# A change to a kernel

A Trainium2 kernel in raw Bass. Each change is traced through the code before it is run; then its result is given, and at the end why.

## The inputs

From the reference program:

~~~python
kernel_name = 'mk_decoder_preln_d1_seqx_r8_2b5367'
~~~

The reference program's inputs, by name, type and shape:

~~~text
x: float32 [16, 64, 512]
ctx_4096: float32 [16, 64, 512]
mask_1x1xSxS2_ff0: float32 [1, 1, 64, 64]
L0_xattn_Wq: float32 [4096, 512]
L0_xattn_Wk: float32 [1024, 512]
L0_xattn_Wv: float32 [1024, 512]
L0_xattn_Wo: float32 [512, 4096]
L0_xattn_q_norm_w: float32 [128]
L0_xattn_k_norm_w: float32 [128]
L0_ffn_gate_w: float32 [16, 512]
L0_ffn_bias: float32 [16]
L0_ffn_Wg: float32 [16, 256, 512]
L0_ffn_Wu: float32 [16, 256, 512]
L0_ffn_Wd: float32 [16, 512, 256]
L0_ffn_Sg: float32 [256, 512]
L0_ffn_Su: float32 [256, 512]
L0_ffn_Sd: float32 [512, 256]
~~~

## The kernel

This version passes the check below. Parts that the changes do not touch are left out, as marked.

~~~python
from contextlib import ExitStack
import concourse.bass as bass
# ... lines 3 to 8 stand in the diff
P = 128
B, S, D = 16, 64, 512
T = B * S
NT = T // P
KC = D // P
# ... lines 14 to 21 stand in the diff
HALF = D // 2
LG = 8
NJ = HALF // LG
# ... lines 25 to 31 stand in the diff
        def sem(name):
            return ctx.enter_context(nc.semaphore(name))
        ps = ctx.enter_context(nc.psum_tensor("ps", [P, 8, BANK], F32))
        ident = sb("ident", [P, P])
        swap = sb("swap", [P, P])
        blockmask = sb("blockmask", [P, 32])
        ones = sb("ones", [P, P], F16)
# ... lines 39 to 57 left out
        x_res = sb("x_res", [P, NT, D])
        ctx_hi = sb("ctx_hi", [P, KC, T], F16)
        ctx_lo = sb("ctx_lo", [P, KC, T], F16)
        hT_hi = sb("hT_hi", [P, KC, T], F16)
        hT_lo = sb("hT_lo", [P, KC, T], F16)
        reg_x = sb("reg_x", [P, 4096])
        reg_h = sb("reg_h", [P, 4096])
        reg_a = sb("reg_a", [P, 4096])
        reg_b = sb("reg_b", [P, 4096])
        reg_c = sb("reg_c", [P, 4096])
# ... lines 68 to 73 left out
        h_tok = reg_h[:, :].rearrange("p (t d) -> p t d", t=NT)
        def halves(region, n=2048):
# ... lines 76 to 82 left out
        wq_st = sb("wq_st", [P, KC, BANK])
        wq_hi = sb("wq_hi", [P, KC, BANK], F16)
        wq_lo = sb("wq_lo", [P, KC, BANK], F16)
        wkv_st = sb("wkv_st", [P, KC, 2 * HD])
        wkv_hi = sb("wkv_hi", [P, KC, 2 * HD], F16)
        wkv_lo = sb("wkv_lo", [P, KC, 2 * HD], F16)
        wo_st = sb("wo_st", [P, HG, D])
        wo_hi = sb("wo_hi", [P, HG, D], F16)
        wo_lo = sb("wo_lo", [P, HG, D], F16)
        sq32 = sb("sq32", [P, 2, BANK])
        k32 = sb("k32", [P, 2, BANK])
        ksq32 = sb("ksq32", [P, 2, BANK])
        ksq_hi = sb("ksq_hi", [P, 2, BANK], F16)
        ksq_lo = sb("ksq_lo", [P, 2, BANK], F16)
        rk = sb("rk", [P, 2, BANK])
        k_hi = sb("k_hi", [P, T], F16)
        k_lo = sb("k_lo", [P, T], F16)
        v_hi = sb("v_hi", [P, NT, HD], F16)
        v_lo = sb("v_lo", [P, NT, HD], F16)
        rq = sb("rq", [P, 32])
# ... lines 103 to 123 stand in the diff
        wgu_in, wd_in = sem("wgu_in"), sem("wd_in")
        zeroed, consts, dve_consts = sem("zeroed"), sem("consts"), sem("dve_consts")
        chain = sem("chain")
        ctx_hi_done, ctx_split = sem("ctx_hi_done"), sem("ctx_split")
        stats1, swapped, var_ready, lnvar_ready, rstd_ready = (
            sem("stats1"), sem("swapped"), sem("var_ready"), sem("lnvar_ready"), sem("rstd_ready"))
        h1_done, x_plus_h = sem("h1_done"), sem("x_plus_h")
        qT1_ps, qT1_done = sem("qT1_ps"), sem("qT1_done")
        gram, s1_shift, e1_done, p1_done = sem("gram"), sem("s1_shift"), sem("e1_done"), sem("p1_done")
        msg, x1_done, x1_moved = sem("msg"), sem("x1_done"), sem("x1_moved")
        h_done, hT_ps, hT_hi_done, hT_split = sem("h_done"), sem("hT_ps"), sem("hT_hi_done"), sem("hT_split")
# ... lines 135 to 140 left out
        q_hi_done, sq32_done, sq_hi_done, sq_split, q_split = (
# ... lines 142 to 151 left out
        ln_q, rq_done, ln_k, rk_done, o_added = (
            sem("ln_q"), sem("rq_done"), sem("ln_k"), sem("rk_done"), sem("o_added"))
        gate_hi_done, gate_split, logits, sig_exp, cw_done = (
            sem("gate_hi_done"), sem("gate_split"), sem("logits"), sem("sig_exp"), sem("cw_done"))
        wgu_hi_done, wgu_split, wd_hi_done, wd_split = (
            sem("wgu_hi_done"), sem("wgu_split"), sem("wd_hi_done"), sem("wd_split"))
# ... lines 158 to 163 stand in the diff
            xh_d = x_half.rearrange("p (n l) -> p n l", n=B)
            for j in range(4):
                sp.dma_start(xh[:, 4 * j:4 * j + 4, :], xh_d[:, 4 * j:4 * j + 4, :]).then_inc(x_in[j], 16)
            sp.dma_start(wq_st[:, :, :], wq[0]).then_inc(wq_in, 16)
            sp.dma_start(wkv_st[:, :, :], wkv[0]).then_inc(wkv_in, 16)
            sp.dma_start(wo_st[:, :, :], wo[0]).then_inc(wo_in, 16)
            x_pairs = xh.rearrange("p (t b) l -> p t b l", b=2)
            sp.wait_ge(x1_done, 8)
            for half in range(2):
                for b in range(2):
                    sp.dma_start(x_res[b * S:(b + 1) * S, :, half * HALF:(half + 1) * HALF],
                                 x_pairs[half * S:(half + 1) * S, :, b, :]).then_inc(x1_moved, 16)
            with sp.Fori(1, G) as g:
                sp.wait_ge(wq_split, g * KC)
                sp.dma_start(wq_st[:, :, :], wq[g]).then_inc(wq_in, 16)
                sp.wait_ge(wkv_split, g * 2)
                sp.dma_start(wkv_st[:, :, :], wkv[g]).then_inc(wkv_in, 16)
# ... lines 181 to 198 stand in the diff
            pool.memset(swap[:, :], 0.0).then_inc(zeroed, 1)
            pool.memset(blockmask[:, :], 0.0).then_inc(zeroed, 1)
            pool.memset(ones[:, :], 1.0).then_inc(consts, 1)
            pool.memset(eps_ln[:, :], EPS).then_inc(consts, 1)
            pool.memset(eps_q[:, :], 4096.0 * HD * EPS).then_inc(consts, 1)
            pool.wait_ge(zeroed, 3)
            pool.affine_select(out=ident[:, :], in_=ident[:, :], compare_op=ALU.not_equal, fill=1.0,
                               base=0, pattern=[[-1, P]], channel_multiplier=1).then_inc(consts, 1)
            pool.affine_select(out=swap[:, 0:64], in_=swap[:, 0:64], compare_op=ALU.not_equal, fill=1.0,
                               base=-64, pattern=[[-1, 64]], channel_multiplier=1).then_inc(consts, 1)
            pool.affine_select(out=swap[:, 64:128], in_=swap[:, 64:128], compare_op=ALU.not_equal, fill=1.0,
                               base=0, pattern=[[-1, 64]], channel_multiplier=1).then_inc(consts, 1)
            for q in range(4):
                rows = slice(32 * q, 32 * q + 32)
                pool.wait_ge(consts, 6 + 2 * q)
                pool.affine_select(out=blockmask[rows, 0:16], in_=blockmask[rows, 0:16], compare_op=ALU.is_ge,
                                   fill=NEG, base=15, pattern=[[0, 16]], channel_multiplier=-1).then_inc(consts, 1)
# ... lines 216 to 221 stand in the diff
                                   ALU.subtract).then_inc(ctx_split, 1)
            pool.wait_ge(h1_done, B)
            for j in range(4):
                n = slice(4 * j, 4 * j + 4)
# ... lines 226 to 260 left out
            pool.wait_ge(mask_in, 32)
            with pool.Fori(0, G - 2) as i:
# ... lines 263 to 275 stand in the diff
            act.dma_start(ctx_st, ctx_t.rearrange("p (k t) -> p k t", k=KC)).then_inc(ctx_in, 16)
            act.dma_start(mask_sb[0:S, :], mask).then_inc(mask_in, 16)
            act.dma_start(mask_sb[S:P, :], mask).then_inc(mask_in, 16)
            act.dma_start(norm_sb[:, :], qk_norm).then_inc(small_in, 16)
            act.dma_start(gate_st[:, :, :], gate_t.rearrange("p (k e) -> p k e", k=KC)).then_inc(small_in, 16)
# ... lines 281 to 293 left out
            def wkv_chunk(c):
                act.activation(wkv_hi[:, 2 * c:2 * c + 2, :], wkv_st[:, 2 * c:2 * c + 2, :], ACT.Copy,
                               scale=WS).then_inc(wkv_hi_done, 1)
# ... lines 297 to 414 left out
            with act.Fori(0, G - 2) as i:
                iteration(i, True, True, True)
            iteration(G - 2, True, True, False)
# ... lines 418 to 456 stand in the diff
            def then(ins):
# ... lines 458 to 463 stand in the diff
                    last = dve.bn_stats(bnst[:, n, :], xh[:, n, :])
                then(last)
            for n in range(B):
                last = dve.bn_aggr(mv[:, n, :], bnst[:, n, :])
            last.then_inc(stats1, 1)
# ... lines 469 to 639 left out
            with dve.Fori(0, G - 2) as i:
                iteration(i, True, True, True)
            iteration(G - 2, True, True, False)
            iteration(G - 1, True, False, False)
# ... lines 644 to 660 stand in the diff
            then(dve.tensor_tensor(score[:, :, :], score[:, :, :],
                                   bias_sb[:, :].unsqueeze(1).to_broadcast([P, NT, E]), ALU.add))
# ... lines 663 to 699 stand in the diff
                n = len(terms) * len(chunks)
                m = 0
                for c in chunks:
                    for lhsT, rhs in terms:
                        last = pe.matmul(dst, lhsT(c), rhs(c), start=(m == 0), stop=(m == n - 1))
                        m += 1
                return last
            def parts(lhs_hi, lhs_lo, rhs_hi, rhs_lo):
                return [(lhs_hi, rhs_hi), (lhs_hi, rhs_lo), (lhs_lo, rhs_hi)]
# ... lines 709 to 714 left out
            for jh in range(2):
                for half in range(2):
                    rows = slice(half * S, half * S + S)
# ... lines 718 to 886 left out
            with pe.Fori(1, G - 1) as i:
                iteration(i, True, True)
            iteration(G - 1, True, False)
            transpose_tokens(NT, 4)
            pe.wait_ge(gate_split, 1)
# ... lines 892 to 928 stand in the diff
    import numpy as np
    import concourse.bacc as bacc
    from concourse.bass_utils import run_bass_kernel_spmd
# ... lines 932 to 938 left out
    gu = np.concatenate([np.concatenate([Wg, Sg[None]]), np.concatenate([Wu, Su[None]])], axis=1)
    down = np.concatenate([Wd, Sd[None]])
    arrays = {
# ... lines 942 to 948 left out
        "gate_t": chunked(np.asarray(L0_ffn_gate_w)).reshape(P, KC * E),
        "bias": np.broadcast_to(np.asarray(L0_ffn_bias), (P, E)),
        "wgu": chunked(gu),
        "wd": chunked(down),
    }
# ... lines 954 to 960 stand in the diff
~~~

## The check

Each version is built for the chip and then run in the instruction-level simulator with its race detector on. The run must end, and the outputs must be finite and agree with the reference within bounds. A version can fail by a data race, a semaphore race, a deadlock, NaN or inf, wrong values, a read of memory that it has not written, or a refusal by the build. The simulator fills memory that was never written with NaN and refuses most reads of bytes that still belong to an earlier tile. The race detector takes semaphore waits and drains, with what follows from them, as order. Queue order serves between TensorE's matmuls and transposes, except in the row-tile case below; on another engine it does not order a compute instruction's write after an earlier compute instruction's read, whatever the distance. It also counts as data races, when nothing orders them, two engines on one PSUM bank and 32-partition quadrant, reads included; two matmuls from different row tiles of one tiling mode into one bank and quadrant; and two Pool instructions in which different Q7 cores both read or both write the same 16 partitions, the cores being counted from each operand's start partition. A wait on an engine's compute instruction covers its earlier compute instructions. Most reads of SBUF or PSUM bytes last written under another tensor's name are refused, padding included.

## Change 1, to the kernel above

~~~diff
--- before.py
+++ after.py
@@ -3,6 +3,7 @@
 from concourse import mybir
 F32 = mybir.dt.float32
 F16 = mybir.dt.float16
+I32 = mybir.dt.int32
 ALU = mybir.AluOpType
 ACT = mybir.ActivationFunctionType
 AX = mybir.AxisListType
@@ -14,8 +15,17 @@
 H, G, HD = 32, 8, 128
 HG = H // G
 E, I = 16, 256
-NE = E + 1
+TOPK = 4
+SHARED = E
 IC = I // P
+SW = 112
+TS = 2 * SW
+TILES = (T * TOPK + E * (TS - 1)) // TS
+NS = 2 * TILES
+NTK = NT * TOPK
+NJT = -(-T // TS)
+HI8 = 8
+HROW = D + E
 EPS = 1e-5
 WS = 64.0
 NEG = -1e30
@@ -25,7 +35,7 @@
 BANK = 512
 def ev(i, per, j):
     return i * per + (j + 1)
-def decoder_kernel(nc, x_half, ctx_t, mask, wq, wkv, wo, qk_norm, gate_t, bias, wgu, wd, out):
+def decoder_kernel(nc, x_half, ctx_t, mask, wq, wkv, wo, qk_norm, gate_t, bias, wgu, wd, h_rows, out):
     with ExitStack() as ctx:
         def sb(name, shape, dt=F32):
             return ctx.enter_context(nc.sbuf_tensor(name, shape, dt))
@@ -103,21 +113,70 @@
         rowmax = sb("rowmax", [P, 4, 8])
         rowsum = sb("rowsum", [P, 4, 8])
         rowinv = sb("rowinv", [P, 4, 8])
-        wgu_st = reg_c[:, 0:2048].rearrange("p (k n) -> p k n", k=KC)
-        wd_st = reg_c[:, 2048:3072].rearrange("p (k n) -> p k n", k=IC)
-        wgu_hi, wgu_lo = wq_hi, wq_lo
-        wd_hi = wkv_hi[:, :, :].rearrange("p k n -> p (k n)").rearrange("p (k n) -> p k n", k=IC)
-        wd_lo = wkv_lo[:, :, :].rearrange("p k n -> p (k n)").rearrange("p (k n) -> p k n", k=IC)
+        def flat(buf):
+            return buf[:, :, :].rearrange("p k n -> p (k n)")
+        wgu_st = [reg[:, 0:2048].rearrange("p (k n) -> p k n", k=KC) for reg in (reg_c, reg_x)]
+        wd_st = [reg[:, 2048:3072].rearrange("p (k n) -> p k n", k=IC) for reg in (reg_c, reg_x)]
+        wgu_hi, wgu_lo = (wq_hi, wo_hi), (wq_lo, wo_lo)
+        wd_hi = [w.rearrange("p (k n) -> p k n", k=IC) for w in (flat(wkv_hi), reg_x[:, 3072:3584].bitcast(F16))]
+        wd_lo = [w.rearrange("p (k n) -> p k n", k=IC) for w in (flat(wkv_lo), reg_x[:, 3584:4096].bitcast(F16))]
         z_hi = reg_a[:, 0:1024].bitcast(F16).rearrange("p (c t) -> p c t", c=IC)
         z_lo = reg_a[:, 1024:2048].bitcast(F16).rearrange("p (c t) -> p c t", c=IC)
         silu = reg_a[:, 2048:3072].rearrange("p (u n) -> p u n", u=2)
         z32 = reg_a[:, 3072:4096].rearrange("p (u n) -> p u n", u=2)
+        on_b = reg_b[:, 0:NTK * SW // 2].bitcast(F16).rearrange("p (c s) -> p c s", s=SW)
+        on_a = reg_b[:, 2048:2048 + NTK * NS // 2].bitcast(F16).rearrange("p (c s) -> p c s", s=NS)
+        on_tok = flat(wq_st)[:, 0:NTK * NS // 2].bitcast(F16).rearrange("p (c s) -> p c s", s=NS)
+        def pair(region, col, n, dt=F32):
+            words = n if dt == F32 else n // 2
+            return [region[:, col + i * words:col + (i + 1) * words].bitcast(dt) if dt != F32 else
+                    region[:, col + i * words:col + (i + 1) * words] for i in range(2)]
+        tz_hi = [w.rearrange("p (c s) -> p c s", c=IC) for w in pair(reg_b, 0, IC * TS, F16)]
+        tz_lo = [w.rearrange("p (c s) -> p c s", c=IC) for w in pair(reg_b, IC * TS, IC * TS, F16)]
+        tsilu, tz32 = (w.rearrange("p (c s) -> p c s", c=IC) for w in pair(reg_b, 2 * IC * TS, IC * TS))
+        h_slot = [w.rearrange("p (h d) -> p h d", h=2) for w in pair(reg_b, 4 * IC * TS, 2 * HROW)]
+        tT_hi = [w.rearrange("p (k s) -> p k s", k=KC) for w in pair(flat(k32), 0, KC * TS, F16)]
+        tT_lo = [w.rearrange("p (k s) -> p k s", k=KC) for w in pair(flat(ksq32), 0, KC * TS, F16)]
+        y = [w.rearrange("p (h d) -> p h d", h=2) for w in pair(reg_h, 0, 2 * D)]
         score = sb("score", [P, NT, E])
         left = sb("left", [P, NT, E])
         top8 = sb("top8", [P, NT, 8])
-        sel = sb("sel", [P, NT, E])
+        sel = sb("sel", [P, NT, E], F16)
         wsum = sb("wsum", [P, NT])
-        cw = sb("cw", [P, NT, NE])
+        cw = sb("cw", [P, NT, E])
+        below = sb("below", [P, P], F16)
+        row_no = sb("row_no", [P, 1])
+        count_up = sb("count_up", [P, P])
+        tile_steps = sb("tile_steps", [P, NJT])
+        hi_steps = sb("hi_steps", [P, HI8])
+        lo_steps = sb("lo_steps", [P, HI8 - 1])
+        tok_no = sb("tok_no", [P, NT])
+        dump_no = sb("dump_no", [P, NS])
+        before = sb("before", [P, E, E])
+        offs = sb("offs", [P, NT + 1, E])
+        tiles = sb("tiles", [P, E])
+        first_tile = sb("first_tile", [P, E])
+        past_tile = sb("past_tile", [P, E])
+        eid = sb("eid", [P, TILES])
+        eid_int = sb("eid_int", [P, TILES], I32)
+        def carve(buf, *widths):
+            ends = [sum(widths[:i]) for i in range(len(widths) + 1)]
+            return [flat(buf)[:, i:j] for i, j in zip(ends, ends[1:])]
+        tile_cmp, steps_cmp, key, key8 = carve(sq32, TILES * E, NTK * HI8, NT * E, NT * 8)
+        tile_cmp = tile_cmp.rearrange("p (n e) -> p n e", e=E)
+        steps_cmp = steps_cmp.rearrange("p (c j) -> p c j", j=HI8)
+        key = key.rearrange("p (t e) -> p t e", e=E)
+        key8 = key8.rearrange("p (t k) -> p t k", k=8)
+        need, is_eid, slot, slot_hi, slot_lo, slot_rest, slot_a, slot_b, dump, row_f = carve(
+            rk, E * NJT, TILES * E, NTK, NTK, NTK, NTK, NTK, NTK, NS, NS)
+        need = need.rearrange("p (e j) -> p e j", j=NJT)
+        is_eid = is_eid.rearrange("p (n e) -> p n e", e=E)
+        from_row = sb("from_row", [P, NS], I32)
+        to_row = sb("to_row", [P, NS], I32)
+        from_now = sb("from_now", [P, 2, 2], I32)
+        to_now = sb("to_now", [P, 2, 2], I32)
+        cw_cmp = sb("cw_cmp", [P, 2, 2, E])
+        cw_slot = sb("cw_slot", [P, 2, 2])
         x_in = [sem(f"x_in{j}") for j in range(4)]
         ctx_in, mask_in, small_in = sem("ctx_in"), sem("mask_in"), sem("small_in")
         wq_in, wkv_in, wo_in = sem("wq_in"), sem("wkv_in"), sem("wo_in")
@@ -158,6 +217,23 @@
         gu_ps, silu_done, z32_done, z_hi_done, z_split = (
             sem("gu_ps"), sem("silu_done"), sem("z32_done"), sem("z_hi_done"), sem("z_split"))
         d_ps, d_added, stored = sem("d_ps"), sem("d_added"), sem("stored")
+        numbers, tables, h_stored, cw_stored = sem("numbers"), sem("tables"), sem("h_stored"), sem("cw_stored")
+        sel_done, rank_ps, eid_done, onehots, slot_ps, rows_done = (
+            sem("sel_done"), sem("rank_ps"), sem("eid_done"), sem("onehots"), sem("slot_ps"), sem("rows_done"))
+        now, gathered, scattered = sem("now"), sem("gathered"), sem("scattered")
+        tT_ps, tT_hi_done, tT_split, cw_slot_done = sem("tT_ps"), sem("tT_hi_done"), sem("tT_split"), sem("cw_slot_done")
+        tgu_ps, tsilu_done, tz32_done, tz_hi_done, tz_split = (
+            sem("tgu_ps"), sem("tsilu_done"), sem("tz32_done"), sem("tz_hi_done"), sem("tz_split"))
+        cw_cmp_done = sem("cw_cmp_done")
+        td_ps, y_done = sem("td_ps"), sem("y_done")
+        def rounds(eng, step):
+            for r in range(1, 5):
+                step(r, r % 2, r)
+            with eng.Fori(2, TILES // 2 - 1) as m:
+                step(2 * m + 1, 1, 5)
+                step(2 * m + 2, 0, 6)
+            for r in (TILES - 1, TILES):
+                step(r, r % 2, r)
         block = ctx.enter_context(nc.Block())
         @block.sync
         def _(sp):
@@ -181,18 +257,40 @@
                 sp.wait_ge(wo_split, g * HG)
                 sp.dma_start(wo_st[:, :, :], wo[g]).then_inc(wo_in, 16)
             sp.wait_ge(ssq_q_ps, G)
-            sp.dma_start(wgu_st, wgu[0]).then_inc(wgu_in, 16)
-            sp.dma_start(wd_st, wd[0]).then_inc(wd_in, 16)
-            with sp.Fori(1, NE) as e:
-                sp.wait_ge(wgu_split, e * KC)
-                sp.dma_start(wgu_st, wgu[e]).then_inc(wgu_in, 16)
-                sp.wait_ge(wd_split, e * IC)
-                sp.dma_start(wd_st, wd[e]).then_inc(wd_in, 16)
-            out_t = out.rearrange("(t p) d -> p t d", p=P)
+            sp.dma_start(wgu_st[0], wgu[SHARED]).then_inc(wgu_in, 16)
+            sp.dma_start(wd_st[0], wd[SHARED]).then_inc(wd_in, 16)
+            rows = h_rows.rearrange("(t p) d -> p t d", p=P)
+            sp.wait_ge(h_done, 2 * NT)
+            sp.dma_start(rows[:, :, 0:D], h_tok).then_inc(h_stored, 16)
+            sp.wait_ge(cw_done, 1)
+            sp.dma_start(rows[:, :, D:HROW], cw[:, :, :]).then_inc(h_stored, 16)
+            def load_expert(n, par):
+                e = sp.value_load(eid_int[0:1, bass.ds(n, 1)], min_val=0, max_val=E - 1)
+                return (wgu[bass.ds(e, 1), :, :, :].rearrange("o p k n -> p (o k) n"),
+                        wd[bass.ds(e, 1), :, :, :].rearrange("o p k n -> p (o k) n"))
+            sp.wait_ge(eid_done, 1)
+            for r in (1, 2):
+                gu_src, d_src = load_expert(r - 1, r % 2)
+                if r == 2:
+                    sp.wait_ge(wgu_split, KC * (r - 1))
+                sp.dma_start(wgu_st[r % 2], gu_src).then_inc(wgu_in, 16)
+                if r == 2:
+                    sp.wait_ge(wd_split, IC * (r - 1))
+                sp.dma_start(wd_st[r % 2], d_src).then_inc(wd_in, 16)
             for t in range(NT):
-                sp.wait_ge(d_added, ev(NE - 1, NT, t))
-                sp.dma_start(out_t[:, t, :], x_res[:, t, :]).then_inc(stored, 16)
-            sp.wait_ge(stored, 16 * NT)
+                sp.wait_ge(d_added, t + 1)
+                sp.dma_start(out[t * P:(t + 1) * P, :], x_res[:, t, :]).then_inc(stored, 16)
+            for i in range(2):
+                sp.dma_start(out[T + i * SW:T + (i + 1) * SW, :], x_res[0:SW, i, :]).then_inc(stored, 16)
+            with sp.Fori(1, TILES // 2) as m:
+                for par in (1, 0):
+                    r = 2 * m + (1 if par else 2)
+                    gu_src, d_src = load_expert(r - 1, par)
+                    sp.wait_ge(wgu_split, (r - 1) * KC)
+                    sp.dma_start(wgu_st[par], gu_src).then_inc(wgu_in, 16)
+                    sp.wait_ge(wd_split, (r - 1) * IC)
+                    sp.dma_start(wd_st[par], d_src).then_inc(wd_in, 16)
+            sp.wait_ge(scattered, 2 * 16 * TILES)
         @block.gpsimd
         def _(pool):
             pool.memset(ident[:, :], 0.0).then_inc(zeroed, 1)
@@ -216,6 +314,21 @@
                 pool.wait_ge(consts, 7 + 2 * q)
                 pool.affine_select(out=blockmask[rows, 16:32], in_=blockmask[rows, 16:32], compare_op=ALU.is_ge,
                                    fill=NEG, base=-16, pattern=[[0, 16]], channel_multiplier=1).then_inc(consts, 1)
+            pool.wait_ge(consts, 14)
+            iotas = [0]
+            def iota(buf, pattern, base, per_row):
+                if iotas[0]:
+                    pool.wait_ge(numbers, iotas[0])
+                iotas[0] += 1
+                pool.iota(buf, pattern=pattern, base=base, channel_multiplier=per_row,
+                          allow_small_or_imprecise_dtypes=True).then_inc(numbers, 1)
+            iota(count_up[:, :], [[1, P]], 0, 0)
+            iota(row_no[:, :], [[1, 1]], 0, 1)
+            iota(tile_steps[:, :], [[TS, NJT]], 0, 0)
+            iota(hi_steps[:, :], [[HI8 * SW, HI8]], HI8 * SW, 0)
+            iota(lo_steps[:, :], [[SW, HI8 - 1]], SW, 0)
+            iota(tok_no[:, :], [[P, NT]], -T, 1)
+            iota(dump_no[:, :], [[0, TILES], [SW, 2]], 0, 1)
             for c in range(KC):
                 pool.wait_ge(ctx_hi_done, c + 1)
                 pool.tensor_tensor(ctx_lo[:, c, :], ctx_st[:, c, :], ctx_hi[:, c, :],
@@ -263,13 +376,53 @@
                 iteration(i, True, True, True)
             iteration(G - 2, True, True, False)
             iteration(G - 1, True, False, False)
-            with pool.Fori(0, NE) as e:
-                for u in range(4):
-                    pool.wait_ge(z_hi_done, ev(e, 4, u))
-                    c, th = u % 2, u // 2
-                    cols = slice(th * BANK, th * BANK + BANK)
-                    pool.tensor_tensor(z_lo[:, c, cols], z32[:, u % 2, :], z_hi[:, c, cols],
-                                       ALU.subtract).then_inc(z_split, 1)
+            for u in range(4):
+                pool.wait_ge(z_hi_done, u + 1)
+                c, th = u % 2, u // 2
+                cols = slice(th * BANK, th * BANK + BANK)
+                pool.tensor_tensor(z_lo[:, c, cols], z32[:, u % 2, :], z_hi[:, c, cols],
+                                   ALU.subtract).then_inc(z_split, 1)
+            def gather(r, par, copies):
+                pool.tensor_copy(from_now[0:SW, par, :], from_row[0:SW, bass.ds((r - 1) * 2, 2)]).then_inc(now, 1)
+                pool.wait_ge(now, copies)
+                pool.nop(nofuse=True)
+                for h in range(2):
+                    pool.indirect_dma_start(h_slot[par][0:SW, h, :], None, h_rows, bass.IndirectOffsetOnAxis(
+                        ap=from_now[0:SW, par, h:h + 1], axis=0)).then_inc(gathered, 16)
+            def scatter(r, par, n, copies):
+                pool.wait_ge(y_done, 2 * r)
+                if n >= 2:
+                    pool.wait_ge(scattered, 32 * (r - 1))
+                pool.nop(nofuse=True)
+                pool.tensor_copy(to_now[0:SW, par, :], to_row[0:SW, bass.ds((r - 1) * 2, 2)]).then_inc(now, 1)
+                pool.wait_ge(now, copies)
+                if n == 1:
+                    pool.wait_ge(stored, 16 * (NT + 2))
+                pool.nop(nofuse=True)
+                for h in range(2):
+                    pool.indirect_dma_start(out, bass.IndirectOffsetOnAxis(ap=to_now[0:SW, par, h:h + 1], axis=0),
+                                            y[par][0:SW, h, :], None, compute_op=ALU.add).then_inc(scattered, 16)
+            def step(r, par, n):
+                ahead = r + 2
+                if n <= TILES - 2:
+                    pool.wait_ge(tT_ps, 2 * r)
+                    pool.nop(nofuse=True)
+                    gather(ahead, par, ahead + (r - 3 if n >= 3 else 0))
+                else:
+                    ahead = TILES
+                if n >= 3:
+                    scatter(r - 2, par, n - 2, ahead + r - 2)
+                for c in range(IC):
+                    pool.wait_ge(tz_hi_done, 2 * (r - 1) + c + 1)
+                    pool.tensor_tensor(tz_lo[par][:, c, :], tz32[:, c, :], tz_hi[par][:, c, :],
+                                       ALU.subtract).then_inc(tz_split, 1)
+            pool.wait_ge(rows_done, 1)
+            pool.wait_ge(h_stored, 32)
+            for r in (1, 2):
+                gather(r, r % 2, r)
+            rounds(pool, step)
+            for r in (TILES - 1, TILES):
+                scatter(r, r % 2, r, TILES + r)
         @block.scalar
         def _(act):
             act.preload_act_table_set("natural_log_exp_and_others")
@@ -418,39 +571,83 @@
             iteration(G - 1, True, False, False)
             ln_rstd(3, NT)
             transposed_hi(NT, 4)
-            def expert_weights_hi(e):
-                act.wait_ge(wgu_in, 16 * e + 16)
-                for c in range(KC):
-                    act.activation(wgu_hi[:, c, :], wgu_st[:, c, :], ACT.Copy, scale=WS).then_inc(wgu_hi_done, 1)
-            def down_weights_hi(e):
-                act.wait_ge(wd_in, 16 * e + 16)
-                for c in range(IC):
-                    act.activation(wd_hi[:, c, :], wd_st[:, c, :], ACT.Copy, scale=WS).then_inc(wd_hi_done, 1)
-            def gated(e, u):
-                act.wait_ge(gu_ps, ev(e, 4, u))
-                act.activation(silu[:, u % 2, :], ps[:, 2 * (u % 2), :], ACT.Silu, scale=1.0 / WS).then_inc(silu_done, 1)
-            def z_hi_part(e, u):
-                act.wait_ge(z32_done, ev(e, 4, u))
+            def expert_weights_hi(r, par, c):
+                if c == 0:
+                    act.wait_ge(wgu_in, 16 * r + 16)
+                act.activation(wgu_hi[par][:, c, :], wgu_st[par][:, c, :], ACT.Copy, scale=WS).then_inc(wgu_hi_done, 1)
+            def down_weights_hi(r, par, c):
+                if c == 0:
+                    act.wait_ge(wd_in, 16 * r + 16)
+                act.activation(wd_hi[par][:, c, :], wd_st[par][:, c, :], ACT.Copy, scale=WS).then_inc(wd_hi_done, 1)
+            act.wait_ge(q_split, 8 * G)
+            for c in range(KC):
+                expert_weights_hi(0, 0, c)
+            for c in range(IC):
+                down_weights_hi(0, 0, c)
+            act.wait_ge(logits, 1)
+            act.activation(score[:, :, :], ps[:, 7, 0:NT * E].rearrange("p (t e) -> p t e", e=E), ACT.Exp,
+                           scale=-1.0 / WS).then_inc(sig_exp, 1)
+            def z_hi_part(u):
+                act.wait_ge(z32_done, u + 1)
                 c, th = u % 2, u // 2
                 act.activation(z_hi[:, c, th * BANK:(th + 1) * BANK], z32[:, u % 2, :], ACT.Copy).then_inc(z_hi_done, 1)
-            def expert(e, more):
-                for u in range(4):
-                    gated(e, u)
-                    if u == 0:
-                        down_weights_hi(e)
-                    if u >= 1:
-                        z_hi_part(e, u - 1)
-                z_hi_part(e, 3)
+            for u in range(4):
+                act.wait_ge(gu_ps, u + 1)
+                if u >= 2:
+                    act.wait_ge(z32_done, u - 1)
+                act.activation(silu[:, u % 2, :], ps[:, 2 * (u % 3), :], ACT.Silu, scale=1.0 / WS).then_inc(silu_done, 1)
+                if u >= 1:
+                    z_hi_part(u - 1)
+            z_hi_part(3)
+            def slots_hi(r, par):
+                for j in range(2):
+                    act.wait_ge(tT_ps, 2 * (r - 1) + j + 1)
+                    act.activation(tT_hi[par][:, 2 * j:2 * j + 2, :],
+                                   ps[:, 4 + j, 0:2 * TS].rearrange("p (k s) -> p k s", k=2),
+                                   ACT.Copy).then_inc(tT_hi_done, 1)
+            def gated(r, c):
+                act.wait_ge(tgu_ps, 2 * (r - 1) + c + 1)
+                act.activation(tsilu[:, c, :], ps[:, c, 0:TS], ACT.Silu, scale=1.0 / WS).then_inc(tsilu_done, 1)
+            def gated_hi(r, par, c):
+                act.wait_ge(tz32_done, 2 * (r - 1) + c + 1)
+                act.activation(tz_hi[par][:, c, :], tz32[:, c, :], ACT.Copy).then_inc(tz_hi_done, 1)
+            def weighted(r, par, n, h):
+                act.wait_ge(td_ps, 2 * (r - 1) + h + 1)
+                if h == 0:
+                    act.wait_ge(cw_slot_done, r)
+                    if n >= 3:
+                        act.wait_ge(scattered, 32 * (r - 2))
+                act.activation(y[par][0:SW, h, :], ps[0:SW, 6 + h, :], ACT.Copy,
+                               scale=cw_slot[0:SW, par, h:h + 1]).then_inc(y_done, 1)
+            def step(r, par, n):
+                more = n < TILES
                 if more:
-                    expert_weights_hi(e + 1)
-            act.wait_ge(q_split, 8 * G)
-            expert_weights_hi(0)
-            act.wait_ge(logits, 1)
-            act.activation(score[:, :, :], ps[:, 0, 0:NT * E].rearrange("p (t e) -> p t e", e=E), ACT.Exp,
-                           scale=-1.0 / WS).then_inc(sig_exp, 1)
-            with act.Fori(0, NE - 1) as e:
-                expert(e, True)
-            expert(NE - 1, False)
+                    slots_hi(r + 1, 1 - par)
+                    if n == 1:
+                        act.wait_ge(gu_ps, 4)
+                    else:
+                        act.wait_ge(tgu_ps, 2 * (r - 1))
+                    expert_weights_hi(r + 1, 1 - par, 0)
+                    expert_weights_hi(r + 1, 1 - par, 1)
+                gated(r, 0)
+                if more:
+                    expert_weights_hi(r + 1, 1 - par, 2)
+                gated_hi(r, par, 0)
+                if more:
+                    expert_weights_hi(r + 1, 1 - par, 3)
+                gated(r, 1)
+                down_weights_hi(r, par, 0)
+                gated_hi(r, par, 1)
+                down_weights_hi(r, par, 1)
+                if n >= 2:
+                    for h in range(2):
+                        weighted(r - 1, 1 - par, n - 1, h)
+            for c in range(KC):
+                expert_weights_hi(1, 1, c)
+            slots_hi(1, 1)
+            rounds(act, step)
+            for h in range(2):
+                weighted(TILES, TILES % 2, TILES, h)
         @block.vector
         def _(dve):
             steps = [0]
@@ -458,6 +655,11 @@
                 steps[0] += 1
                 ins.then_inc(chain, 1)
                 dve.wait_ge(chain, steps[0])
+            dve.wait_ge(numbers, 7)
+            dve.tensor_scalar(below[:, :], count_up[:, :], row_no[:, 0:1], None, ALU.is_gt)
+            dve.tensor_tensor(before[:, :, :], count_up[:, 0:E].unsqueeze(1).to_broadcast([P, E, E]),
+                              count_up[:, 0:E].unsqueeze(2).to_broadcast([P, E, E]), ALU.is_lt)
+            then(dve.memset(offs[:, 0, :], 0.0))
             for j in range(4):
                 dve.wait_ge(x_in[j], 16)
                 for n in range(4 * j, 4 * j + 4):
@@ -644,17 +846,22 @@
             dve.wait_ge(o_added, NT * G)
             layer_norm(3)
             transposed_lo(NT, 4)
-            def gu_lo(e):
-                for c in range(KC):
-                    dve.wait_ge(wgu_hi_done, ev(e, KC, c))
-                    dve.scalar_tensor_tensor(wgu_lo[:, c, :], wgu_st[:, c, :], WS, wgu_hi[:, c, :],
-                                             ALU.mult, ALU.subtract).then_inc(wgu_split, 1)
-            def d_lo(e):
-                for c in range(IC):
-                    dve.wait_ge(wd_hi_done, ev(e, IC, c))
-                    dve.scalar_tensor_tensor(wd_lo[:, c, :], wd_st[:, c, :], WS, wd_hi[:, c, :],
-                                             ALU.mult, ALU.subtract).then_inc(wd_split, 1)
-            gu_lo(0)
+            def expert_weights_lo(r, par, c):
+                dve.wait_ge(wgu_hi_done, KC * r + c + 1)
+                dve.scalar_tensor_tensor(wgu_lo[par][:, c, :], wgu_st[par][:, c, :], WS, wgu_hi[par][:, c, :],
+                                         ALU.mult, ALU.subtract).then_inc(wgu_split, 1)
+            def down_weights_lo(r, par, c):
+                dve.wait_ge(wd_hi_done, IC * r + c + 1)
+                dve.scalar_tensor_tensor(wd_lo[par][:, c, :], wd_st[par][:, c, :], WS, wd_hi[par][:, c, :],
+                                         ALU.mult, ALU.subtract).then_inc(wd_split, 1)
+            def shared_z(u):
+                dve.wait_ge(silu_done, u + 1)
+                if u >= 2:
+                    dve.wait_ge(z_split, u - 1)
+                dve.scalar_tensor_tensor(z32[:, u % 2, :], ps[:, 2 * (u % 3) + 1, :], 1.0 / WS, silu[:, u % 2, :],
+                                         ALU.mult, ALU.mult).then_inc(z32_done, 1)
+            for c in range(KC):
+                expert_weights_lo(0, 0, c)
             dve.wait_ge(sig_exp, 1)
             then(dve.tensor_scalar(score[:, :, :], score[:, :, :], 1.0, None, ALU.add))
             then(dve.reciprocal(score[:, :, :], score[:, :, :]))
@@ -663,37 +870,128 @@
             for t in range(NT):
                 last = dve.max(top8[:, t, :], score[:, t, :])
             then(last)
-            then(dve.tensor_reduce(wsum[:, :], top8[:, :, 0:4], AX.X, ALU.add))
-            then(dve.memset(top8[:, :, 4:8], -NEG))
+            then(dve.tensor_reduce(wsum[:, :], top8[:, :, 0:TOPK], AX.X, ALU.add))
+            then(dve.memset(top8[:, :, TOPK:8], -NEG))
             for t in range(NT):
                 last = dve.match_replace(left[:, t, :], top8[:, t, :], score[:, t, :], NEG)
             then(last)
-            then(dve.tensor_tensor(sel[:, :, :], left[:, :, :], score[:, :, :], ALU.not_equal))
-            then(dve.tensor_tensor(sel[:, :, :], sel[:, :, :], score[:, :, :], ALU.mult))
-            then(dve.tensor_scalar(wsum[:, :], wsum[:, :], 1e-20, WS, ALU.add, ALU.mult))
+            dve.tensor_tensor(sel[:, :, :], left[:, :, :], score[:, :, :], ALU.not_equal).then_inc(sel_done, 1)
+            dve.tensor_scalar(wsum[:, :], wsum[:, :], 1e-20, WS, ALU.add, ALU.mult).then_inc(sel_done, 1)
+            for c in range(IC):
+                down_weights_lo(0, 0, c)
+            dve.wait_ge(sel_done, 2)
+            dve.tensor_tensor(cw[:, :, :], sel[:, :, :], score[:, :, :], ALU.mult)
             then(dve.reciprocal(wsum[:, :], wsum[:, :]))
-            then(dve.tensor_tensor(cw[:, :, 0:E], sel[:, :, :], wsum[:, :].unsqueeze(2).to_broadcast([P, NT, E]), ALU.mult))
-            then(dve.memset(cw[:, :, E:NE], 1.0 / WS))
-            def expert(e, more):
-                for u in range(4):
-                    dve.wait_ge(silu_done, ev(e, 4, u))
-                    if u >= 2:
-                        dve.wait_ge(z_split, ev(e, 4, u - 2))
-                    dve.scalar_tensor_tensor(z32[:, u % 2, :], ps[:, 2 * (u % 2) + 1, :], 1.0 / WS, silu[:, u % 2, :],
-                                             ALU.mult, ALU.mult).then_inc(z32_done, 1)
-                    if u == 0:
-                        d_lo(e)
-                for t in range(NT):
-                    dve.wait_ge(d_ps, ev(e, NT, t))
-                    dve.scalar_tensor_tensor(x_res[:, t, :], ps[:, 4 + t % 4, :], cw[:, t, bass.ds(e, 1)],
-                                             x_res[:, t, :], ALU.mult, ALU.add).then_inc(d_added, 1)
-                    if more and t < KC:
-                        dve.wait_ge(wgu_hi_done, ev(e + 1, KC, t))
-                        dve.scalar_tensor_tensor(wgu_lo[:, t, :], wgu_st[:, t, :], WS, wgu_hi[:, t, :],
-                                                 ALU.mult, ALU.subtract).then_inc(wgu_split, 1)
-            with dve.Fori(0, NE - 1) as e:
-                expert(e, True)
-            expert(NE - 1, False)
+            dve.tensor_tensor(cw[:, :, :], cw[:, :, :], wsum[:, :].unsqueeze(2).to_broadcast([P, NT, E]),
+                              ALU.mult).then_inc(cw_done, 1)
+            shared_z(0)
+            dve.wait_ge(rank_ps, 1)
+            rank = ps[:, 6, 0:NT * E].rearrange("p (t e) -> p t e", e=E)
+            total = ps[:, 6, NT * E:2 * NT * E].rearrange("p (t e) -> p t e", e=E)
+            for t in range(NT):
+                then(dve.tensor_tensor(offs[:, t + 1, :], offs[:, t, :], total[:, t, :], ALU.add))
+            then(dve.tensor_tensor(need[:, :, :], offs[:, NT, :].unsqueeze(2).to_broadcast([P, E, NJT]),
+                                   tile_steps[:, :].unsqueeze(1).to_broadcast([P, E, NJT]), ALU.is_gt))
+            then(dve.tensor_reduce(tiles[:, :], need[:, :, :], AX.X, ALU.add))
+            then(dve.tensor_tensor(before[:, :, :], before[:, :, :],
+                                   tiles[:, :].unsqueeze(1).to_broadcast([P, E, E]), ALU.mult))
+            then(dve.tensor_reduce(first_tile[:, :], before[:, :, :], AX.X, ALU.add))
+            then(dve.tensor_tensor(past_tile[:, :], first_tile[:, :], tiles[:, :], ALU.add))
+            then(dve.tensor_tensor(tile_cmp[:, :, :], past_tile[:, :].unsqueeze(1).to_broadcast([P, TILES, E]),
+                                   count_up[:, 0:TILES].unsqueeze(2).to_broadcast([P, TILES, E]), ALU.is_le))
+            then(dve.tensor_reduce(eid[:, :], tile_cmp[:, :, :], AX.X, ALU.add))
+            then(dve.tensor_scalar(eid[:, :], eid[:, :], float(E - 1), None, ALU.min))
+            dve.tensor_copy(eid_int[:, :], eid[:, :]).then_inc(eid_done, 1)
+            shared_z(1)
+            then(dve.tensor_scalar(first_tile[:, :], first_tile[:, :], float(TS), 1.0, ALU.mult, ALU.add))
+            then(dve.tensor_tensor(key[:, :, :], offs[:, 0:NT, :],
+                                   first_tile[:, :].unsqueeze(1).to_broadcast([P, NT, E]), ALU.add))
+            then(dve.tensor_tensor(key[:, :, :], key[:, :, :], rank, ALU.add))
+            then(dve.tensor_tensor(key[:, :, :], key[:, :, :], sel[:, :, :], ALU.mult))
+            for t in range(NT):
+                last = dve.max(key8[:, t, :], key[:, t, :])
+            then(last)
+            then(dve.tensor_scalar(slot[:, :].rearrange("p (t k) -> p t k", k=TOPK), key8[:, :, 0:TOPK], -1.0, None,
+                                   ALU.add))
+            hi_cmp, lo_cmp = steps_cmp[:, :, :], steps_cmp[:, :, 0:HI8 - 1]
+            then(dve.tensor_tensor(hi_cmp, slot[:, :].unsqueeze(2).to_broadcast([P, NTK, HI8]),
+                                   hi_steps[:, :].unsqueeze(1).to_broadcast([P, NTK, HI8]), ALU.is_ge))
+            then(dve.tensor_reduce(slot_hi[:, :], hi_cmp, AX.X, ALU.add))
+            then(dve.scalar_tensor_tensor(slot_rest[:, :], slot_hi[:, :], -float(HI8 * SW), slot[:, :],
+                                          ALU.mult, ALU.add))
+            then(dve.tensor_tensor(lo_cmp, slot_rest[:, :].unsqueeze(2).to_broadcast([P, NTK, HI8 - 1]),
+                                   lo_steps[:, :].unsqueeze(1).to_broadcast([P, NTK, HI8 - 1]), ALU.is_ge))
+            then(dve.tensor_reduce(slot_lo[:, :], lo_cmp, AX.X, ALU.add))
+            dve.scalar_tensor_tensor(slot_a[:, :], slot_hi[:, :], float(HI8), slot_lo[:, :], ALU.mult, ALU.add)
+            then(dve.scalar_tensor_tensor(slot_b[:, :], slot_lo[:, :], -float(SW), slot_rest[:, :], ALU.mult, ALU.add))
+            shared_z(2)
+            dve.tensor_tensor(on_a, slot_a[:, :].unsqueeze(2).to_broadcast([P, NTK, NS]),
+                              count_up[:, 0:NS].unsqueeze(1).to_broadcast([P, NTK, NS]), ALU.is_equal)
+            then(dve.tensor_tensor(on_b, slot_b[:, :].unsqueeze(2).to_broadcast([P, NTK, SW]),
+                                   count_up[:, 0:SW].unsqueeze(1).to_broadcast([P, NTK, SW]), ALU.is_equal))
+            shared_z(3)
+            for t in range(NT):
+                ks = slice(t * TOPK, (t + 1) * TOPK)
+                last = dve.tensor_scalar(on_tok[:, ks, :], on_a[:, ks, :], tok_no[:, t:t + 1], None, ALU.mult)
+            last.then_inc(onehots, 1)
+            def shared_add(t):
+                dve.wait_ge(d_ps, t + 1)
+                dve.scalar_tensor_tensor(x_res[:, t, :], ps[:, t % 4, :], 1.0 / WS, x_res[:, t, :],
+                                         ALU.mult, ALU.add).then_inc(d_added, 1)
+            for t in range(4):
+                shared_add(t)
+            dve.wait_ge(slot_ps, 1)
+            then(dve.scalar_tensor_tensor(dump[0:SW, :], ps[0:SW, 7, 0:NS], 0.0, dump_no[0:SW, :],
+                                          ALU.is_equal, ALU.mult))
+            then(dve.scalar_tensor_tensor(row_f[0:SW, :], ps[0:SW, 7, 0:NS], float(T), dump[0:SW, :],
+                                          ALU.add, ALU.add))
+            dve.tensor_copy(to_row[0:SW, :], row_f[0:SW, :])
+            dve.tensor_scalar(from_row[0:SW, :], row_f[0:SW, :], float(T - 1), None, ALU.min).then_inc(rows_done, 1)
+            for c in range(KC):
+                expert_weights_lo(1, 1, c)
+            for t in range(4, NT):
+                shared_add(t)
+            then(dve.tensor_tensor(is_eid[:, :, :], eid[:, :].unsqueeze(2).to_broadcast([P, TILES, E]),
+                                   count_up[:, 0:E].unsqueeze(1).to_broadcast([P, TILES, E]), ALU.is_equal))
+            def slots_lo(r, par):
+                for j in range(2):
+                    dve.wait_ge(tT_hi_done, 2 * (r - 1) + j + 1)
+                    dve.tensor_tensor(tT_lo[par][:, 2 * j:2 * j + 2, :],
+                                      ps[:, 4 + j, 0:2 * TS].rearrange("p (k s) -> p k s", k=2),
+                                      tT_hi[par][:, 2 * j:2 * j + 2, :], ALU.subtract).then_inc(tT_split, 1)
+            def gated_up(r, n, c):
+                dve.wait_ge(tsilu_done, 2 * (r - 1) + c + 1)
+                if n >= 2:
+                    dve.wait_ge(tz_split, 2 * (r - 2) + c + 1)
+                dve.scalar_tensor_tensor(tz32[:, c, :], ps[:, c, 256:256 + TS], 1.0 / WS, tsilu[:, c, :],
+                                         ALU.mult, ALU.mult).then_inc(tz32_done, 1)
+            def slot_weights(r, par, n):
+                if n >= 3:
+                    dve.wait_ge(y_done, 2 * (r - 2))
+                dve.wait_ge(gathered, 32 * r)
+                dve.tensor_tensor(cw_cmp[0:SW, par, :, :], h_slot[par][0:SW, :, D:HROW],
+                                  is_eid[0:SW, bass.ds(r - 1, 1), :].to_broadcast([SW, 2, E]),
+                                  ALU.mult).then_inc(cw_cmp_done, 1)
+                dve.wait_ge(cw_cmp_done, r)
+                dve.tensor_reduce(cw_slot[0:SW, par, :], cw_cmp[0:SW, par, :, :], AX.X, ALU.add).then_inc(cw_slot_done, 1)
+            def step(r, par, n):
+                more = n < TILES
+                if more:
+                    slots_lo(r + 1, 1 - par)
+                    expert_weights_lo(r + 1, 1 - par, 0)
+                    expert_weights_lo(r + 1, 1 - par, 1)
+                gated_up(r, n, 0)
+                if more:
+                    expert_weights_lo(r + 1, 1 - par, 2)
+                    expert_weights_lo(r + 1, 1 - par, 3)
+                gated_up(r, n, 1)
+                for c in range(IC):
+                    down_weights_lo(r, par, c)
+                if more:
+                    slot_weights(r + 1, 1 - par, n + 1)
+            slots_lo(1, 1)
+            slot_weights(1, 1, 1)
+            rounds(dve, step)
         @block.tensor
         def _(pe):
             def product(dst, terms, chunks):
@@ -892,37 +1190,96 @@
             pe.wait_ge(hT_split, 2 * NT)
             for t in range(NT):
                 rows = slice(t * P, (t + 1) * P)
-                last = product(ps[:, 0, t * E:(t + 1) * E],
+                last = product(ps[:, 7, t * E:(t + 1) * E],
                                parts(lambda c: hT_hi[:, c, rows], lambda c: hT_lo[:, c, rows],
                                      lambda c: gate_hi[:, c, :], lambda c: gate_lo[:, c, :]), range(KC))
             last.then_inc(logits, 1)
-            pe.wait_ge(sig_exp, 1)
-            def expert(e, first):
-                pe.wait_ge(wgu_split, e * KC + KC)
-                for u in range(4):
-                    c, th = u % 2, u // 2
-                    cols = slice(th * BANK, (th + 1) * BANK)
-                    if not (first and u < 2):
-                        pe.wait_ge(z32_done, 4 * e + (u - 1))
+            def shared_unit(u):
+                if u == 0:
+                    pe.wait_ge(wgu_split, KC)
+                if u == 3:
+                    pe.wait_ge(z32_done, 1)
+                c, th = u % 2, u // 2
+                cols = slice(th * BANK, (th + 1) * BANK)
+                for gu in range(2):
+                    w = slice(gu * I + c * P, gu * I + (c + 1) * P)
+                    last = product(ps[:, 2 * (u % 3) + gu, :],
+                                   parts(lambda k: wgu_hi[0][:, k, w], lambda k: wgu_lo[0][:, k, w],
+                                         lambda k: hT_hi[:, k, cols], lambda k: hT_lo[:, k, cols]), range(KC))
+                last.then_inc(gu_ps, 1)
+            def shared_down(t):
+                if t % 4 == 0:
+                    pe.wait_ge(z_split, 2 + t // 2)
+                if t == 0:
+                    pe.wait_ge(wd_split, IC)
+                    pe.wait_ge(z32_done, 4)
+                if t >= 4:
+                    pe.wait_ge(d_added, t - 3)
+                rows = slice(t * P, (t + 1) * P)
+                product(ps[:, t % 4, :],
+                        parts(lambda c: z_hi[:, c, rows], lambda c: z_lo[:, c, rows],
+                              lambda c: wd_hi[0][:, c, :], lambda c: wd_lo[0][:, c, :]), range(IC)).then_inc(d_ps, 1)
+            shared_unit(0)
+            pe.wait_ge(sel_done, 1)
+            chosen = sel[:, :, :].rearrange("p t e -> p (t e)")
+            pe.matmul(ps[:, 6, 0:NT * E], below[:, :], chosen, start=True, stop=True)
+            pe.matmul(ps[:, 6, NT * E:2 * NT * E], ones[:, :], chosen, start=True, stop=True).then_inc(rank_ps, 1)
+            for u in range(1, 4):
+                shared_unit(u)
+            for t in range(4):
+                shared_down(t)
+            pe.wait_ge(onehots, 1)
+            for k in range(NTK):
+                last = pe.matmul(ps[0:SW, 7, 0:NS], on_b[:, k, :], on_tok[:, k, :], start=(k == 0), stop=(k == NTK - 1))
+            last.then_inc(slot_ps, 1)
+            for t in range(4, NT):
+                shared_down(t)
+            def transpose_slots(r, par, n):
+                pe.wait_ge(gathered, 32 * r)
+                if n >= 2:
+                    pe.wait_ge(tT_split, 2 * (r - 1))
+                for j in range(2):
+                    for k in range(2):
+                        for h in range(2):
+                            c = 2 * j + k
+                            col = k * TS + h * SW
+                            last = pe.transpose(ps[:, 4 + j, col:col + SW], h_slot[par][0:SW, h, c * P:(c + 1) * P],
+                                                ident[0:SW, 0:SW])
+                    last.then_inc(tT_ps, 1)
+            def gate_up(r, par, n):
+                pe.wait_ge(tT_split, 2 * r)
+                pe.wait_ge(wgu_split, KC * r + KC)
+                for c in range(IC):
+                    if n >= 2:
+                        pe.wait_ge(tz32_done, 2 * (r - 2) + c + 1)
                     for gu in range(2):
                         w = slice(gu * I + c * P, gu * I + (c + 1) * P)
-                        last = product(ps[:, 2 * (u % 2) + gu, :],
-                                       parts(lambda k: wgu_hi[:, k, w], lambda k: wgu_lo[:, k, w],
-                                             lambda k: hT_hi[:, k, cols], lambda k: hT_lo[:, k, cols]), range(KC))
-                    last.then_inc(gu_ps, 1)
-                pe.wait_ge(wd_split, e * IC + IC)
-                for t in range(NT):
-                    if t % 4 == 0:
-                        pe.wait_ge(z_split, 4 * e + 2 + t // 2)
-                    if not (first and t < 4):
-                        pe.wait_ge(d_added, NT * e + (t - 3))
-                    rows = slice(t * P, (t + 1) * P)
-                    product(ps[:, 4 + t % 4, :],
-                            parts(lambda c: z_hi[:, c, rows], lambda c: z_lo[:, c, rows],
-                                  lambda c: wd_hi[:, c, :], lambda c: wd_lo[:, c, :]), range(IC)).then_inc(d_ps, 1)
-            expert(0, True)
-            with pe.Fori(1, NE) as e:
-                expert(e, False)
+                        last = product(ps[:, c, 256 * gu:256 * gu + TS],
+                                       parts(lambda k: wgu_hi[par][:, k, w], lambda k: wgu_lo[par][:, k, w],
+                                             lambda k: tT_hi[par][:, k, :], lambda k: tT_lo[par][:, k, :]), range(KC))
+                    last.then_inc(tgu_ps, 1)
+            def down(r, par, n):
+                pe.wait_ge(wd_split, IC * r + IC)
+                pe.wait_ge(tz_split, 2 * r)
+                for h in range(2):
+                    if n >= 2:
+                        pe.wait_ge(y_done, 2 * (r - 2) + h + 1)
+                    rows = slice(h * SW, (h + 1) * SW)
+                    product(ps[0:SW, 6 + h, :],
+                            parts(lambda c: tz_hi[par][:, c, rows], lambda c: tz_lo[par][:, c, rows],
+                                  lambda c: wd_hi[par][:, c, :], lambda c: wd_lo[par][:, c, :]),
+                            range(IC)).then_inc(td_ps, 1)
+            def step(r, par, n):
+                if n < TILES:
+                    transpose_slots(r + 1, 1 - par, n + 1)
+                if n == 1:
+                    pe.wait_ge(d_added, NT)
+                gate_up(r, par, n)
+                if n >= 2:
+                    down(r - 1, 1 - par, n - 1)
+            transpose_slots(1, 1, 1)
+            rounds(pe, step)
+            down(TILES, TILES % 2, TILES)
 def kernel(x, ctx_4096, mask_1x1xSxS2_ff0, L0_xattn_Wq, L0_xattn_Wk, L0_xattn_Wv, L0_xattn_Wo,
            L0_xattn_q_norm_w, L0_xattn_k_norm_w, L0_ffn_gate_w, L0_ffn_bias, L0_ffn_Wg, L0_ffn_Wu,
            L0_ffn_Wd, L0_ffn_Sg, L0_ffn_Su, L0_ffn_Sd):
@@ -954,7 +1311,8 @@
     nc = bacc.Bacc("TRN2", target_bir_lowering=False, num_devices=1)
     arrays = {f"in_{k}": np.ascontiguousarray(v) for k, v in arrays.items()}
     args = [nc.dram_tensor(k, v.shape, F32, kind="ExternalInput").ap() for k, v in arrays.items()]
-    out = nc.dram_tensor("out_x", (T, D), F32, kind="ExternalOutput").ap()
-    decoder_kernel(nc, *args, out)
+    h_rows = nc.dram_tensor("h_rows", (T, HROW), F32).ap()
+    out = nc.dram_tensor("out_x", (T + TS, D), F32, kind="ExternalOutput").ap()
+    decoder_kernel(nc, *args, h_rows, out)
     r = run_bass_kernel_spmd(nc, [arrays], core_ids=[0])
-    return r.results[0]["out_x"].reshape(B, S, D)
+    return r.results[0]["out_x"][0:T].reshape(B, S, D)
~~~

### Trace

1. Hunks in order.
- Constants: TOPK=4, SW=112, TS=224, TILES=(4096+16·223)//224=34, NS=68, NTK=32, NJT=5, HROW=528.
- `h_rows` becomes a DRAM argument.
- Buffers: two-deep `wgu_st`/`wd_st` (reg_c, reg_x), weight pairs over wq/wo/wkv/reg_x, routing tables carved from sq32 and rk, tile buffers in reg_b, k32, ksq32 and reg_h.
- New semaphores, and `rounds`.
- SP: stores `h_rows`, loads experts by register, stores `out`.
- Pool: iotas, gathers, scatters with add.
- ACT, DVE, PE: shared expert, then 34 rounds.
- Host: `out` has T+TS rows and is sliced back.

2. Sizes. sq32 carve: 544+256+128+64=992 of 1024. rk carve: 80+544+192+136=952 of 1024. reg_b: on_b 0..1792, on_a 2048..3136; the tile views run 0..448, 448..896, 896..1344, 1344..1792, and h_slot 1792..3904 of 4096. k32 pair: 896 of 1024. y: 2048 of 4096. All fit. New SBUF is about 3.8 KiB net; lines 39 to 57 are left out, so the total cannot be formed.

3. `rounds`: r=1..4, then m=2..15 gives r=5..32, then 33 and 34. Parity is r%2 throughout, so the trips meet without a gap.

4. Routing values. `below[k,m]` is m>k, so the matmul counts earlier rows. `tiles` is the ceiling of count/224, and first_tile its prefix. Slots are below 7616; hi ≤ 8 and lo ≤ 7, so slot_a ≤ 67 and slot_b < 112. `tok_no` runs from -1024 to -1, exact in F16. An empty slot sums to 0 and gets T+p+112h, at most 1247 of 1248 rows. The numbers are right.

5. PSUM in the shared phase. Logits sit in bank 7, rank in bank 6, units in pairs 0-1, 2-3, 4-5. Unit 3 returns to banks 0-1 behind `pe.wait_ge(z32_done, 1)`, which follows the ACT read through silu_done. The slot matmul into bank 7 waits `onehots`, later than sig_exp. `gate_up` of round 1 follows `d_added` NT. Banks 4 and 5 in `transpose_slots(1)` follow gathered, hence rows_done, hence shared_z(3). These are ordered.

6. Weight reuse. `expert_weights_hi(r+1)` overwrites buffers of round r-1 after `act.wait_ge(tgu_ps, 2 * (r - 1))`. `down_weights_hi(r)` follows weighted(r-2), which waited td_ps. SP reloads `wgu_st[par]` behind `wgu_split` (r-1)·KC, that is, rounds 0..r-2 split. The buffer is free.

7. Do the completion counts of these loads identify a load? SP issues round 1: `sp.dma_start(wgu_st[1]...).then_inc(wgu_in, 16)`. For r=2 it waits only `wgu_split` ≥ 4, the shared expert's four pieces, then issues into wgu_st[0] with the same `wgu_in`. Nothing waits for round 1's load in between. ACT for round 1 waits `act.wait_ge(wgu_in, 16 * r + 16)` = 32. The shared load gave 16, so the remaining 16 can come from round 1, from round 2, or from a mix.

8. A middle trip, r=5: SP waits wgu_split ≥ 16, so rounds 0..3 are split, while round 4's load may still be in flight. ACT's wait for round 4 is at 80, which round 5's increments can fill. `wd_in` is the same. The Trainium skill's DMA page says two DMAs in flight sharing one semaphore let a wait pass before the earlier data has landed, and that completion is not FIFO per issuing engine. The printed code has no closing line.

9. `gathered` has the same shape, and earlier. Pool runs `for r in (1, 2): gather(r, r % 2, r)`: four DMAs of 16 on one semaphore, with waits only on `now` between. PE's `transpose_slots(1,1,1)` waits `gathered` ≥ 32, and DVE's slot_weights(1) does too. Round 2's two DMAs can help supply that 32 while h_slot[1] is not yet fully written. The unchanged `x_in` uses one semaphore per chunk, while these streams do not.

10. `scattered`: scatter r waits 32·(r-1) first, so only one round is in flight and its full count is used. `stored` is waited at 160, all ten. `h_stored` is waited at 32, both. These are sound. Row indices within one scatter are unique.

11. Is h_slot free when it is regathered? Pool step r: `pool.wait_ge(tT_ps, 2 * r)`, then gather(r+2) into h_slot[par], all 528 columns. DVE also reads `h_slot[par][0:SW, :, D:HROW]` in slot_weights(r), at the end of DVE step r-1, signalling `cw_cmp_done`. Pool never waits on cw_cmp_done or cw_slot_done before that gather. Its previous wait, tz_hi_done 2(r-1), reaches back to gated_up(r-1, 1), which stands before slot_weights(r).

12. Trip r=1: tT_ps=2 comes from PE alone; DVE's slot_weights(1) stands behind slots_lo(1), which needs ACT's copy. gather(3) is therefore unordered against that read. Usually the read comes first in time, but no semaphore says so, so this is an unordered write after read on the 16 weight columns.

13. Other reuse. tT_hi is covered by tT_ps on PE's order; tz_hi by td_ps; tsilu by tz32_done; y by scattered 32(r-2). `from_now` rewrites follow tT_ps, hence gathered. DVE in-place steps are chained by `then`, and steps_cmp is rewritten after the chained reduce.

14. Weighing: two faults remain. The shared DMA semaphores (`gathered`, `wgu_in`, `wd_in`) let a wait be met by a different DMA's increments; the first such wait is round 1's, before gather(3) is even issued. The h_slot write after read is a data race met a little later. Values would most likely come out right, so the detector decides. The forecast is a semaphore race at the first round's waits, with the data race on h_slot as the near alternative.

Verdict before the run: it fails with a semaphore race (chance of passing: 22 in 100).

### Result

The version failed with a semaphore race.

~~~text
SemaphoreRace: Activation (I-1319) waits for semaphore $110 wgu_in >= 32, which can be met by SP (I-110) (incremented it to 32) and also by SP (I-130) (incremented it to 48): on hardware the wait may pass after either.
~~~

## Trying a fix

Step 7 found this: I-110 is round 1's load, I-130 round 2's, and the Activation wait at 32 is round 1's. Steps 8, 9 and 12 cover `wd_in`, `gathered` and the `h_slot` reuse, also mended. Each load or gather must follow its predecessor's full count.

~~~diff
--- before.py
+++ after.py
@@ -274,7 +274,9 @@
                 if r == 2:
                     sp.wait_ge(wgu_split, KC * (r - 1))
+                    sp.wait_ge(wgu_in, 16 * r)
                 sp.dma_start(wgu_st[r % 2], gu_src).then_inc(wgu_in, 16)
                 if r == 2:
                     sp.wait_ge(wd_split, IC * (r - 1))
+                    sp.wait_ge(wd_in, 16 * r)
                 sp.dma_start(wd_st[r % 2], d_src).then_inc(wd_in, 16)
             for t in range(NT):
@@ -288,6 +290,8 @@
                     gu_src, d_src = load_expert(r - 1, par)
                     sp.wait_ge(wgu_split, (r - 1) * KC)
+                    sp.wait_ge(wgu_in, r * 16)
                     sp.dma_start(wgu_st[par], gu_src).then_inc(wgu_in, 16)
                     sp.wait_ge(wd_split, (r - 1) * IC)
+                    sp.wait_ge(wd_in, r * 16)
                     sp.dma_start(wd_st[par], d_src).then_inc(wd_in, 16)
             sp.wait_ge(scattered, 2 * 16 * TILES)
@@ -407,4 +411,6 @@
                 if n <= TILES - 2:
                     pool.wait_ge(tT_ps, 2 * r)
+                    pool.wait_ge(gathered, 32 * (r + 1))
+                    pool.wait_ge(cw_cmp_done, r)
                     pool.nop(nofuse=True)
                     gather(ahead, par, ahead + (r - 3 if n >= 3 else 0))
@@ -420,4 +426,6 @@
             pool.wait_ge(h_stored, 32)
             for r in (1, 2):
+                if r == 2:
+                    pool.wait_ge(gathered, 32)
                 gather(r, r % 2, r)
             rounds(pool, step)
~~~

Before load r the counts stand at 16·r, and before gather r+2 at 32·(r+1), so later increments follow the counted ones. `cw_cmp_done` ≥ r closes the weight-column race. The new waits need only transfers already issued and a DVE step that depends on Pool no later than step r-2, so no cycle arises. The remaining risk is a hidden fault in the routing phase, the paired accumulating scatters or left-out lines. Chance of passing: 76 in 100.

The patched version passed the check.

The run confirms that waits on `wgu_in`, `wd_in`, `gathered` and `cw_cmp_done` satisfy the check; no hunk was tested alone, and the patched version was not run on a chip. The patch cures the fault but orders more than needed: two loads or gathers of one stream no longer overlap, though both buffers stay. The try's "must follow its predecessor's full count" is too strong: one semaphore per buffer would also serve.

## Why change 1 failed

The Trainium skill's DMA page says that completion is not FIFO per issuing engine, and that two DMAs in flight sharing one semaphore let a wait pass before the earlier data has landed. So a wait proves a load only if each increment of the semaphore that it does not count is ordered after the wait or after the increments that it counts. Before the change, `sp.wait_ge(wgu_split, e * KC)` held each load until the previous one was split, so only one load at a time was in flight on `wgu_in`. On a chip the failing version could split stale weights.

The trace in hindsight. Step 7 decided it. Step 9's "and earlier" is false: the `gathered` waits come later. ACT waits for `wgu_in` straight after `z_hi_part(3)`; PE reaches `gathered` only after `z_split` 4, which follows that, and DVE only after `wgu_hi_done`. Step 13's "`from_now` rewrites follow tT_ps, hence gathered" is false in the failing version, since round r+1's increments can help fill 32·r; in the patched version the count proves it. Step 6's "The buffer is free" fails in the failing version for the same reason: round r-2 can be split on round r-1's increments, so load r can be issued while load r-2 is still writing that buffer. Step 2's "about 3.8 KiB" is 3780 bytes net, 3.7 KiB before padding. Step 14's "Values would most likely come out right" and step 12's "Usually the read comes first in time" are guesses, not run. The h_slot write after read of steps 11 and 12 holds in the printed code. The patched version closes it with `pool.wait_ge(cw_cmp_done, r)`, but no run reported that race.

To carry over. When DMA loads go from one buffer to two, check that the wait before each new load still proves the previous load on the same semaphore complete; otherwise add that wait, give each buffer in flight its own semaphore, or let the wait count every load that may be in flight on it, as the wait for `stored` does.
